# A change to a kernel

A Trainium2 kernel in raw Bass. Each change is traced through the code before it is run; then its result is given, and at the end why.

## The inputs

The reference program's inputs, by name, type and shape:

~~~text
x: float32 [8, 128, 512]
ctx_4096: float32 [8, 128, 512]
mask_BxSxS2_bk0: bool [8, 128, 128]
L0_attn_conv_w: float32 [3, 512, 384]
L0_attn_conv_b: float32 [384]
L0_attn_wq: float32 [128, 16, 64]
L0_attn_bq: float32 [16, 64]
L0_attn_wk: float32 [128, 16, 64]
L0_attn_bk: float32 [16, 64]
L0_attn_wv: float32 [128, 16, 64]
L0_attn_bv: float32 [16, 64]
L0_attn_wo: float32 [16, 64, 128]
L0_attn_bo: float32 [128]
L0_attn_proj_w: float32 [128, 512]
L0_attn_proj_b: float32 [512]
L0_xattn_position_bias: float32 [32, 128, 128]
L0_xattn_ln_weight: float32 [512]
L0_xattn_w_q: float32 [4096, 512]
L0_xattn_w_k: float32 [4096, 512]
L0_xattn_w_v: float32 [4096, 512]
L0_xattn_w_out: float32 [512, 4096]
L0_ffn_A: float32 [8, 16, 512]
L0_ffn_B: float32 [8, 512, 16]
L0_ffn_Wr: float32 [8, 512]
L0_ffn_br: float32 [8]
~~~

## The kernel

This version passes the check below. Parts that the changes do not touch are left out, as marked.

~~~python
from contextlib import ExitStack
import concourse.bass as bass
from concourse import mybir
F32 = mybir.dt.float32
F32R = mybir.dt.float32r
BF16 = mybir.dt.bfloat16
I32 = mybir.dt.int32
U8 = mybir.dt.uint8
ALU = mybir.AluOpType
ACT = mybir.ActivationFunctionType
AX_X = mybir.AxisListType.X
P = 128
B = 8
D = 512
KT = D // P
TOK = B * P
HALF = TOK // 2
HB = B // 2
PAIRS = 8
ITEMS = 2 * PAIRS
XH = 32
GROUP = 4
GROUPS = XH // GROUP
E = 8
R = 16
PROJ_I = 10
# ... lines 27 to 29 left out
EPS = 1e-5
# ... lines 31 to 33 left out
RING = 4
N_CONV = CONV * KT
WO_AT, PROJ_AT, CTX_AT = 6, 8, 9
# ... lines 37 to 42 stand in the diff
    with ExitStack() as ctx:
        def sb(name, shape, dt=F32):
            return ctx.enter_context(nc.sbuf_tensor(name, shape, dt))
        def sem(name):
            return ctx.enter_context(nc.semaphore(name))
        r_a = sb("r_a", [P, 8192], F32R)
        r_x = sb("r_x", [P, 2 * KT * B * PAD], F32R)
# ... lines 50 to 54 left out
        xpad_r = r_x[:, :].rearrange("p (s k b t) -> p s k b t", s=2, k=KT, b=B)
# ... lines 56 to 60 left out
        xt_r = r_x[:, 0:2 * KT * TOK].rearrange("p (s k t) -> p s k t", s=2, k=KT)
# ... lines 62 to 64 left out
        acc = sb("acc", [P, B, D])
        vals = sb("vals", [P, 2, HB, D])
        va = vals[:, :, :, :].rearrange("p u b c -> p (u b c)").rearrange("p (b c) -> p b c", b=HB)
        qt = sb("qt", [P, HALF])
        kt_ = sb("kt", [P, HALF])
        sc = sb("sc", [P, 2, 2, HB, P])
        scb = sc[:, 0, 0, :, :]
        pt = sb("pt", [P, 2, HALF])
        hb = [sc[:, 0, 1, :, :].rearrange("p b k -> p (b k)"), sc[:, 1, 0, :, :].rearrange("p b k -> p (b k)"),
# ... lines 74 to 76 left out
        projb_b, lnw_b = bmrow[:, 0, :], bmrow[:, 1, :]
        maskb = sb("maskb", [P, B, P], BF16)
        mask_u = sb("mask_u", [P, B, P], U8)
        anyv = sb("anyv", [P, B])
# ... lines 81 to 84 left out
        cb = sb("cb", [P, 3])
        bqs, bks, bvs, bos = sb("bqs", [P, PAIRS]), sb("bks", [P, PAIRS]), sb("bvs", [P, PAIRS]), sb("bos", [P, 1])
        aws = sb("aws", [P, KT, P + E])
        bws = sb("bws", [P, D])
        brs = sb("brs", [P, E])
        st = sb("st", [P, B, 6])
        mv = sb("mv", [P, B, 2])
# ... lines 92 to 98 stand in the diff
        scratch = sb("scratch", [P, 1])
        lg = sb("lg", [P, HB, E])
        lmx = sb("lmx", [P, HB])
        lsum = sb("lsum", [P, HB])
        lr = sb("lr", [P, HB])
        scw = sb("scw", [P, HB, E])
        bank = [ctx.enter_context(nc.psum_tensor(f"bank{i}", [P, 512], F32)) for i in range(8)]
        S2, T2, PVB, J0, J1, Y = bank[0:2], bank[2:4], bank[4], bank[5], bank[6], bank[7]
# ... lines 107 to 112 stand in the diff
        cst_ld, mask_ld, lnw_ld = sem("cst_ld"), sem("mask_ld"), sem("lnw_ld")
        w_ld = [sem(f"w_ld{i}") for i in range(RING)]
        pb_ld = [sem(f"pb_ld{h}") for h in range(GROUP)]
        w_hi, w_lo = sem("w_hi"), sem("w_lo")
        tap_ld = [sem(f"tap_ld{t}") for t in range(CONV)]
# ... lines 118 to 125 stand in the diff
        s_mm, s_max, s_exp, s_rcp, s_norm = sem("s_mm"), sem("s_max"), sem("s_exp"), sem("s_rcp"), sem("s_norm")
        t_mm, pt_even, pt_odd, pv_mm, o_hi, o_lo, wo_mm, y_hi, y_lo, pj_mm, pj_add = (
            sem("t_mm"), sem("pt_even"), sem("pt_odd"), sem("pv_mm"), sem("o_hi"), sem("o_lo"), sem("wo_mm"),
            sem("y_hi"), sem("y_lo"), sem("pj_mm"), sem("pj_add"))
        xv_mm, xv_sb, xq_mm, xq_sb, xk_mm, xk_sb = (
            sem("xv_mm"), sem("xv_sb"), sem("xq_mm"), sem("xq_sb"), sem("xk_mm"), sem("xk_sb"))
        xs_mm, xs_max, xs_exp, xs_rcp, xs_norm, bm_rdy = (
            sem("xs_mm"), sem("xs_max"), sem("xs_exp"), sem("xs_rcp"), sem("xs_norm"), sem("bm_rdy"))
        xt_mm, xp_sb, xpv_mm, xo_hi, xo_lo, xo_mm, xo_add = (
            sem("xt_mm"), sem("xp_sb"), sem("xpv_mm"), sem("xo_hi"), sem("xo_lo"), sem("xo_mm"), sem("xo_add"))
# ... lines 136 to 141 stand in the diff
                   va[:, :, :].rearrange("p b c -> p (b c)")[:, 0:KT * CC],
                   va[:, :, :].rearrange("p b c -> p (b c)")[:, KT * CC:2 * KT * CC]]
        tap_r = r_c[:, :].rearrange("p (s t c) -> p s t c", s=2, t=CONV)
        staged = []
        for m, w in enumerate((wq, wk, wv)):
            for s in range(2):
                c = slice(s * D, s * D + D)
# ... lines 149 to 169 left out
        def _(sp):
            def load_static(pos, src, cols):
                if pos >= RING:
                    sp.wait_ge(w_lo, pos - RING + 1)
                dst = ring[:, slot_of(pos), 0:cols]
                if len(src.shape) == 3:
                    dst = dst.rearrange("p (j c) -> p j c", j=src.shape[1])
                sp.dma_start(dst, src).then_inc(w_ld[slot_of(pos)], 16)
            xv_ = x.rearrange("b t d -> t b d")
            sp.dma_start(acc[:, 0:HB, :], xv_[:, 0:HB, :]).then_inc(x_ld[0], 16)
            for t in range(CONV):
                sp.dma_start(tap_raw[t].rearrange("p (k c) -> p k c", k=KT), cw_v[:, t, :, :]).then_inc(tap_ld[t], 16)
            sp.dma_start(acc[:, HB:B, :], xv_[:, HB:B, :]).then_inc(x_ld[1], 16)
# ... lines 183 to 189 left out
            with sp.Fori(0, GROUPS - 1) as g:
                for j in range(PER_GROUP):
                    m, h, _, _ = group_item(j)
                    if m == "q":
                        sp.wait_ge(bm_rdy, 8 * g + 4 + h + 1)
                        sp.dma_start(pb[:, h, :], pos_v((g + 1) * GROUP, h)).then_inc(pb_ld[h], 16)
                    pos = G0 + PER_GROUP + j
                    sp.wait_ge(w_lo, PER_GROUP * g + pos - RING + 1)
                    src = xw[m][bass.ds((g + 1) * GROUP + h, 1), :, :].rearrange("a p c -> (a p) c")
                    sp.dma_start(ring[:, slot_of(pos), :], src).then_inc(w_ld[slot_of(pos)], 16)
            for b in range(B):
                sp.wait_ge(f_add, b + 1)
                sp.dma_start(out[b], acc[:, b, :]).then_inc(out_st, 16)
            sp.wait_ge(out_st, 16 * B)
        @block.gpsimd
        def _(pool):
            def split_hi(pos, dst, cols):
                pool.wait_ge(w_ld[slot_of(pos)], 16 * (pos // RING + 1))
                nc.gpsimd.tensor_copy(dst, ring[:, slot_of(pos), 0:cols]).then_inc(w_hi, 1)
# ... lines 209 to 217 left out
            for p_ in range(WO_AT + 2):
                _, hi, _, cols = staged[p_]
                split_hi(p_, hi, cols)
            pool.wait_ge(cst_ld, 16 * N_CST)
            pool.wait_ge(xn_rdy, B)
            for b in range(B):
                nc.gpsimd.tensor_tensor(acc[:, b, :], acc[:, b, :], projb_b, ALU.add).then_inc(projb_add, 1)
            pool.wait_ge(cv_mm, 6)
            for p_ in range(PROJ_AT, G0):
                _, hi, _, cols = staged[p_]
                split_hi(p_, hi, cols)
            pool.wait_ge(mask_ld, 16)
            nc.gpsimd.tensor_scalar(maskb[:, :, :], mask_u[:, :, :], 1.0, -MASKED, ALU.subtract, ALU.mult)\
                .then_inc(mask_rdy, 1)
            def bias_mask(c, q):
                h, n = q % GROUP, q // GROUP % 2
                pool.wait_ge(pb_ld[h], 16 * c[1] + 16)
                nc.gpsimd.tensor_tensor(bm[:, q % 2, :, :], maskb[:, HB * n:HB * n + HB, :],
                                        pb[:, h, :].unsqueeze(1).broadcast_to((P, HB, P)), ALU.add)\
                    .then_inc(bm_rdy, 1)
            pool.wait_ge(mask_rdy, 1)
            pool.wait_ge(projb_add, B)
# ... lines 240 to 246 stand in the diff
                for q in range(1, 9):
                    c = 8 * g + q
                    if not last or q < 7:
                        pool.wait_ge(xs_max, 4 * c)
                        bias_mask((c + 1, g + (q + 1) // 8), (q + 1) % 8)
            with pool.Fori(0, GROUPS - 1) as g:
                group(g, False)
            group(GROUPS - 1, True)
        @block.scalar
        def _(act):
            def split_hi(pos):
                act.wait_ge(w_ld[slot_of(pos)], 16 * (pos // RING + 1))
                nc.scalar.activation(group_item(pos - G0)[2], ring[:, slot_of(pos), :], ACT.Copy).then_inc(w_hi, 1)
            def tile_hi(b):
                act.wait_ge(tp_mm, b + 1)
                nc.scalar.activation(xpad_r[:, 0, :, b, 1:1 + P],
                                     bank[b % 2][:, :].rearrange("p (k t) -> p k t", k=KT), ACT.Copy)\
                    .then_inc(xt_hi, 1)
            for t in range(CONV):
                act.wait_ge(tap_ld[t], 16)
                nc.scalar.activation(tap_r[:, 0, t, :], tap_raw[t], ACT.Copy).then_inc(tap_hi, 1)
# ... lines 268 to 273 left out
            for dst, src in small:
                act.dma_start(dst, src).then_inc(cst_ld, 16)
            act.dma_start(lnw_b, lnw.partition_broadcast(P)).then_inc(lnw_ld, 16)
            act.dma_start(mask_u[:, :, :], mask.rearrange("b q k -> q b k")).then_inc(mask_ld, 16)
# ... lines 278 to 289 left out
            for j in range(2, 5):
                conv_hi(j)
            def kh_out(i):
# ... lines 293 to 298 stand in the diff
                for e in range(2):
                    if e == 1 and i + 1 < ITEMS:
                        kh_out(i + 1)
# ... lines 302 to 314 stand in the diff
                    nc.scalar.activation(yt_r[:, 0, n * HALF:(n + 1) * HALF], Y[:, :], ACT.Identity,
                                         bias=bos[:, 0:1]).then_inc(y_hi, 1)
                if i == ITEMS:
                    act.wait_ge(xv_mm, 1)
                    nc.scalar.copy(vals[:, 0, 0, :], J0[:, :]).then_inc(xv_sb, 1)
                if 1 <= i <= ITEMS:
                    act.wait_ge(pv_mm, i)
                    p_ = (i - 1) % PAIRS
                    nc.scalar.activation(ot_r[:, (i - 1) % 2, 0, :], PVB[:, :], ACT.Identity,
                                         bias=bvs[:, p_:p_ + 1]).then_inc(o_hi, 1)
                if i % PAIRS == 0 and i < ITEMS:
# ... lines 326 to 362 stand in the diff
                    nc.scalar.copy(qt[:], J0[:, :]).then_inc(xq_sb, 1)
                if back:
                    act.wait_ge(xt_mm, c)
                    nc.scalar.copy(pt[:, 0, :], TX[:, :]).then_inc(xp_sb, 1)
# ... lines 367 to 372 stand in the diff
                if front:
                    for b in range(HB):
                        act.wait_ge(xs_max, 4 * c + b + 1)
                        t = scb[:, b, :]
                        nc.scalar.activation(t, t, ACT.Exp, scale=-1.0, bias=nmx[:, 0, b:b + 1],
                                             accum_out=sums[:, 0, b:b + 1]).then_inc(xs_exp, 1)
                    if front != "last":
                        act.wait_ge(xv_mm, c + 5)
# ... lines 381 to 391 stand in the diff
                act.wait_ge(tp_mm, 2 * B + b + 1)
                nc.scalar.copy(vals[:, 0, b % HB, :], TURN[b][:, :]).then_inc(xt_hi, 1)
            def gates(n):
                act.wait_ge(lg_rdy, n + 1)
                nc.scalar.activation(lg[:, :, :], lg[:, :, :], ACT.Exp).then_inc(lg_exp, 1)
            def turned(n):
# ... lines 398 to 400 left out
                nc.scalar.copy(kt_[:], GT[n][:, :]).then_inc(gt_sb, 1)
# ... lines 402 to 413 left out
        def _(dve):
            done = [0]
            def link(ins):
                done[0] += 1
                ins.then_inc(dve_seq, 1)
                dve.wait_ge(dve_seq, done[0])
# ... lines 420 to 423 left out
            def split_static(a, z):
                for p_ in range(a, z):
                    if p_ < G0:
                        _, hi, lo, cols = staged[p_]
                        split_lo(p_, 0, hi, lo, cols)
                    else:
                        _, _, hi, lo = group_item(p_ - G0)
                        split_lo(p_, 0, hi, lo, D)
            def rsqrt(cols):
                v, r, t = ve[:, cols], rs[:, cols], nt[:, cols]
                link(nc.vector.tensor_scalar(r.bitcast(I32), v.bitcast(I32), 1, None, ALU.logical_shift_right))
                link(nc.vector.tensor_scalar(r.bitcast(I32), r.bitcast(I32), -1.0, float(0x5F3759DF), ALU.mult, ALU.add))
                for _ in range(3):
# ... lines 437 to 449 stand in the diff
                cols = slice(HB * n, HB * n + HB)
                link(nc.vector.tensor_scalar(ve[:, cols], mv[:, cols, 1], EPS, None, ALU.add))
                rsqrt(cols)
# ... lines 453 to 468 stand in the diff
                    .then_inc(tap_lo, 1)
            def conv_rest(j):
                n, m = divmod(j, 3)
                t = slice(n * HALF, (n + 1) * HALF)
                dve.wait_ge(cv_hi, j + 1)
                nc.vector.scalar_tensor_tensor(qkv_r[:, 1, m, t], CB[j][:, :], cb[:, m:m + 1],
                                               qkv_r[:, 0, m, t].bitcast(F32), ALU.add, ALU.subtract)\
# ... lines 476 to 482 stand in the diff
            for b in range(2, HB + 2):
                norm_lo(b - 2)
                if b < HB:
                    norm_tile(b)
# ... lines 487 to 493 stand in the diff
            conv_rest(0)
            norm_lo(4)
            norm_tile(6)
# ... lines 497 to 505 left out
            def qh_out(i):
                dve.wait_ge(qh_mm, i + 1)
                nc.vector.tensor_scalar(qt[:], J0[:, :], bqs[:, i % PAIRS:i % PAIRS + 1], 0.125,
                                        ALU.add, ALU.mult).then_inc(qh_sb, 1)
            def group_rest(a, z):
                split_static(G0 + a, G0 + z)
# ... lines 512 to 521 stand in the diff
                    for k in range(8):
                        e, b = divmod(k, HB)
                        nc.vector.tensor_tensor_reduce(
                            sc[:, i % 2, e, b, :], S2[e][:, b * P:(b + 1) * P], causal[:], -1.0, BIG,
                            ALU.add, ALU.min, nmx[:, i % 2, k:k + 1]).then_inc(s_max, 1)
                if 1 <= i <= ITEMS:
                    dve.wait_ge(t_mm, i)
                    nc.vector.tensor_copy(pt[:, 1, :], T2[1][:, :]).then_inc(pt_odd, 1)
                if i + 1 < ITEMS:
                    qh_out(i + 1)
                if i < ITEMS:
                    for e in range(2):
                        k = slice(4 * e, 4 * e + 4)
                        dve.wait_ge(s_exp, 8 * i + 4 * e + 4)
                        nc.vector.reciprocal(rinv[:, k], sums[:, i % 2, k]).then_inc(s_rcp, 1)
                        dve.wait_ge(s_rcp, 2 * i + e + 1)
                        t = sc[:, i % 2, e, :, :]
                        nc.vector.tensor_tensor(t, t, rinv[:, k].unsqueeze(2).broadcast_to((P, HB, P)), ALU.mult)\
# ... lines 540 to 549 stand in the diff
                    dve.wait_ge(y_hi, n + 1)
                    nc.vector.scalar_tensor_tensor(yt_r[:, 1, t], Y[:, :], bos[:, 0:1],
                                                   yt_r[:, 0, t].bitcast(F32), ALU.add, ALU.subtract)\
                        .then_inc(y_lo, 1)
                if 1 <= i <= ITEMS:
                    p_, u = (i - 1) % PAIRS, (i - 1) % 2
                    dve.wait_ge(o_hi, i)
                    nc.vector.scalar_tensor_tensor(ot_r[:, u, 1, :], PVB[:, :], bvs[:, p_:p_ + 1],
                                                   ot_r[:, u, 0, :].bitcast(F32), ALU.add, ALU.subtract)\
                        .then_inc(o_lo, 1)
                if i % PAIRS == 0 and i < ITEMS:
                    for m in range(1, B, 2):
                        dve.wait_ge(va_mm, i + m + 1)
                        nc.vector.tensor_copy(va[:, m // 2, D:2 * D], J1[:, :]).then_inc(va_odd, 1)
# ... lines 564 to 604 stand in the diff
                    nc.vector.tensor_tensor(r_o[:, 1, :], TX[:, :], r_o[:, 0, :].bitcast(F32), ALU.subtract)\
                        .then_inc(xo_lo, 1)
                if front:
                    n = q // GROUP % 2
                    dve.wait_ge(xs_mm, c + 1)
                    dve.wait_ge(bm_rdy, c + 1)
                    nc.vector.memset(scratch[:], 0.0)
                    for b in range(HB):
                        nc.vector.tensor_tensor_reduce(
                            scb[:, b, :], SX[:, b * P:(b + 1) * P], bm[:, q % 2, b, :], -1.0, BIG,
                            ALU.add, ALU.min, nmx[:, 0, b:b + 1]).then_inc(xs_max, 1)
                    dve.wait_ge(xs_exp, 4 * c + 4)
                    nc.vector.reciprocal(rinv[:, 0:HB], sums[:, 0, 0:HB]).then_inc(xs_rcp, 1)
                    dve.wait_ge(xs_rcp, 2 * c + 1)
                    nc.vector.tensor_tensor(rinv[:, 0:HB], rinv[:, 0:HB], anyv[:, HB * n:HB * n + HB], ALU.mult)\
                        .then_inc(xs_rcp, 1)
                    dve.wait_ge(xs_rcp, 2 * c + 2)
# ... lines 622 to 638 stand in the diff
                    pos = G0 + PER_GROUP + j
                    _, _, hi, low = group_item(j)
                    dve.wait_ge(w_ld[slot_of(pos)], 16 * (pos // RING + 1) + PER_GROUP // RING * 16 * g)
                    nc.vector.tensor_copy(hi, ring[:, slot_of(pos), :]).then_inc(w_hi, 1)
                    split_lo(pos, base, hi, low, D)
                for q in range(1, 9):
# ... lines 645 to 654 left out
                        split("k", h)
                    if q % GROUP == 0:
                        add_out(c, q // GROUP - 1)
# ... lines 658 to 665 stand in the diff
                        dve.wait_ge(tp_mm, 2 * B + j + 1)
                    centre(hb[j], b).then_inc(xn_rdy, 1)
            def route(n):
                dve.wait_ge(ad_mm, n + 1)
                link(nc.vector.tensor_tensor(lg[:, :, :], ROUTE[n][:, 0:HB * E].rearrange("p (b e) -> p b e", b=HB),
                                             brs[:].unsqueeze(1).broadcast_to((P, HB, E)), ALU.add))
                link(nc.vector.tensor_reduce(lmx[:], lg[:, :, :], AX_X, ALU.max))
                nc.vector.tensor_tensor(lg[:, :, :], lg[:, :, :], lmx[:].unsqueeze(2).broadcast_to((P, HB, E)),
                                        ALU.subtract).then_inc(lg_rdy, 1)
                dve.wait_ge(lg_exp, n + 1)
                link(nc.vector.tensor_reduce(lsum[:], lg[:, :, :], AX_X, ALU.add))
                link(nc.vector.reciprocal(lr[:], lsum[:]))
# ... lines 678 to 683 stand in the diff
                    .then_inc(g_rdy, 1)
            def finish(b):
                dve.wait_ge(f_mm, b + 1)
                nc.vector.tensor_tensor(acc[:, b, :], acc[:, b, :], FB[b % HB][:, :], ALU.add).then_inc(f_add, 1)
            for q in range(1, 9):
                c = 8 * (GROUPS - 1) + q
                quarter(c, q, True, q < 8)
                if q == 8:
                    route(0)
# ... lines 693 to 701 stand in the diff
            route(1)
            for b in range(HB, B):
                finish(b)
        @block.tensor
        def _(pe):
            def three(dst, a, w, first=True, last=True):
# ... lines 708 to 710 left out
            def tile_turn(k, src, dst):
                pe.wait_ge(xn_rdy, k + 1)
                for kt in range(KT):
                    ins = nc.tensor.transpose(dst[:, kt * P:(kt + 1) * P], src[:, kt * P:(kt + 1) * P], ident[:])
                ins.then_inc(tp_mm, 1)
            def first_turn(b):
                if b >= 2:
                    pe.wait_ge(xt_lo, b - 1)
                tile_turn(b, pt[:, b % 2, :], bank[b % 2])
            def conv(n, m, j):
                t, kt = divmod(j, KT)
                ins = three(CB[3 * n + m][:, :].rearrange("p (b t) -> p b t", b=HB),
# ... lines 723 to 725 left out
                if j == N_CONV - 1:
                    ins.then_inc(cv_mm, 1)
# ... lines 728 to 730 left out
            pe.wait_ge(xt_lo, HB)
            for m in range(3):
                for j in range(N_CONV):
                    if m == 0 and j % KT == 0:
                        pe.wait_ge(tap_lo, j // KT + 1)
# ... lines 736 to 738 left out
            pe.wait_ge(xt_lo, B)
# ... lines 740 to 742 left out
            def xvalues(dst, b):
                for kt in range(KT):
                    ins = three(dst, lambda s: ct_r[:, s, kt, b * P:(b + 1) * P],
                                lambda s: w_r["v"][:, s, kt, :], kt == 0, kt == KT - 1)
                ins.then_inc(xv_mm, 1)
# ... lines 748 to 761 left out
            for i in range(ITEMS + 2):
                if i < ITEMS:
# ... lines 764 to 767 left out
                    for b in range(HB):
                        for e in range(2):
                            t, h = slice(b * P, (b + 1) * P), slice(64 * e, 64 * e + 64)
                            ins = nc.tensor.matmul(S2[e][:, t], qt[h, t], kt_[h, t], start=True, stop=True)
                    ins.then_inc(s_mm, 1)
                if 1 <= i <= ITEMS:
                    for e in range(2):
                        pe.wait_ge(s_norm, 2 * i - 1 + e)
                        for b in range(HB):
                            ins = nc.tensor.transpose(T2[e][:, b * P:(b + 1) * P], sc[:, (i - 1) % 2, e, b, :], ident[:])
                    ins.then_inc(t_mm, 1)
                if i + 1 < ITEMS:
                    if i in (PROJ_I + 1, PROJ_I + 2):
                        pe.wait_ge(pj_add, 2 * (i - PROJ_I))
# ... lines 782 to 797 left out
                if i == ITEMS:
                    pe.wait_ge(w_lo, G0 + GROUP)
                    xvalues(J0[:, :], 0)
                if 1 <= i <= ITEMS:
                    p_ = (i - 1) % PAIRS
                    pe.wait_ge(pt_even, i)
                    pe.wait_ge(pt_odd, i)
                    for b in range(HB):
                        for e in range(2):
                            ins = nc.tensor.matmul(PVB[64 * e:64 * e + 64, b * P:(b + 1) * P],
                                                   va[:, b, p_ * P + 64 * e:p_ * P + 64 * e + 64],
                                                   pt[:, e, b * P:(b + 1) * P], start=True, stop=True)
                    ins.then_inc(pv_mm, 1)
                if i % PAIRS == 0 and i < ITEMS:
                    n = i // PAIRS
                    for m in range(B):
# ... lines 814 to 818 left out
                        three((J0, J1)[m % 2][:, :], lambda s: qkv_r[:, s, 2, b * P:(b + 1) * P],
                              lambda s: wqkv_r[:, s, 2, m % 2 * D:(m % 2 + 1) * D]).then_inc(va_mm, 1)
                if i == ITEMS:
                    xvalues(J1[:, :], 1)
                if i in (PROJ_I, PROJ_I + 1):
                    if i == PROJ_I:
                        pe.wait_ge(y_lo, 1)
                        pe.wait_ge(w_lo, PROJ_AT + 1)
# ... lines 827 to 836 stand in the diff
            def xproj(dst, m, h, n):
                src = xt_r if m == "q" else ct_r
                for kt in range(KT):
                    ins = three(dst, lambda s: w_r[m][:, s, h, kt * P:(kt + 1) * P],
                                lambda s: src[:, s, kt, n * HALF:(n + 1) * HALF], kt == 0, kt == KT - 1)
                return ins
            def quarter(g, q, back, front):
# ... lines 844 to 847 left out
                if front:
# ... lines 849 to 852 left out
                    if front == "last" and q == 7:
                        pe.wait_ge(xt_hi, 2 * B + 2)
                    xproj(J0[:, :], "q", h, n).then_inc(xq_mm, 1)
                if back:
                    pe.wait_ge(xs_norm, c)
                    for b in range(HB):
                        ins = nc.tensor.transpose(TX[:, b * P:(b + 1) * P], scb[:, b, :], ident[:])
                    ins.then_inc(xt_mm, 1)
                if front:
# ... lines 862 to 868 stand in the diff
                    for b in range(HB):
                        t = slice(b * P, (b + 1) * P)
                        ins = nc.tensor.matmul(TX[:, t], vals[:, np_, b, hp * P:(hp + 1) * P], pt[:, 0, t],
                                               start=True, stop=True)
                    ins.then_inc(xpv_mm, 1)
                if front:
                    pe.wait_ge(xq_sb, c + 1)
                    pe.wait_ge(xk_sb, c + 1)
                    for b in range(HB):
                        t = slice(b * P, (b + 1) * P)
                        ins = nc.tensor.matmul(SX[:, t], qt[:, t], kt_[:, t], start=True, stop=True)
                    ins.then_inc(xs_mm, 1)
                    if front != "last":
                        if q == GROUP:
                            pe.wait_ge(w_lo, at + PER_GROUP + GROUP)
                        xvalues(J0[:, :], HB * (1 - n) + h)
# ... lines 885 to 926 stand in the diff
                ins.then_inc(ad_mm, 1)
            def combine(n):
                pe.wait_ge(g_rdy, n + 1)
                for j in range(HB):
                    ins = nc.tensor.transpose(GT[n][:, j * P:(j + 1) * P], bmrow[:, n, j * P:(j + 1) * P], ident[:])
                ins.then_inc(gt_mm, 1)
# ... lines 933 to 938 left out
            for q in range(1, 9):
                quarter(GROUPS - 1, q, True, False if q == 8 else "last" if q >= GROUP else True)
            combine(0)
            for b in range(HB, B):
# ... lines 943 to 950 stand in the diff
    import numpy as _np
    import concourse.bacc as _bacc
    from concourse import mybir as _mybir
# ... lines 954 to 989 left out
~~~

## The check

Each version is built for the chip and then run in the instruction-level simulator with its race detector on. The run must end, and the outputs must be finite and agree with the reference within bounds. A version can fail by a data race, a semaphore race, a deadlock, NaN or inf, wrong values, a read of memory that it has not written, or a refusal by the build. The simulator fills memory that was never written with NaN and refuses most reads of bytes that still belong to an earlier tile.

## Change 1, to the kernel above

~~~diff
--- before.py
+++ after.py
@@ -37,6 +37,7 @@
 G0 = CTX_AT + 2 * KT
 PER_GROUP = 4 * GROUP
 SLOT = {"v": [0, 1, 2, 3], "q": [4, 6, 9, 12], "k": [5, 7, 10, 13], "o": [8, 11, 14, 15]}
+FIRST_SPLITS = [(8, 11), (11, 14), (14, 16)]
 ORDER = sorted((i, m, h) for m, s in SLOT.items() for h, i in enumerate(s))
 def decoder_layer(nc, x, ctx_t, mask, conv_w, conv_b, wq, wk, wv, bq, bk, bv, wo, bo, proj_w, proj_b,
                   pos, lnw, xq, xk, xv, xo, aw, bw, br, out):
@@ -92,7 +93,7 @@
         ve = sb("ve", [P, B])
         rs = sb("rs", [P, B])
         nt = sb("nt", [P, B])
-        msq = sb("msq", [P, B])
+        r1, mr, u1 = sb("r1", [P, B]), sb("mr", [P, B]), sb("u1", [P, B])
         nmx = sb("nmx", [P, 2, 8])
         sums = sb("sums", [P, 2, 8])
         rinv = sb("rinv", [P, 8])
@@ -107,6 +108,7 @@
         OB, SX, TX = bank[0:4], bank[4], bank[7]
         CB = [bank[2], bank[3], bank[4], bank[0], bank[1], bank[7]]
         LOW, ROUTE, GT, FB = [J0, bank[2]], [J1, bank[3]], [bank[4], bank[0]], [J0, J1, bank[7], bank[4]]
+        XB = [bank[0], bank[1], bank[0], bank[1]] + bank[0:4]
         TURN = [J0, J1] * 2 + [bank[0], bank[1]] * 2
         PJ = [J0, J1, J0, J1, bank[2], bank[3], bank[4], bank[7]]
         x_ld = [sem(f"x_ld{n}") for n in range(2)]
@@ -118,8 +120,8 @@
         tap_hi, tap_lo = sem("tap_hi"), sem("tap_lo")
         id_rdy, cz_rdy, pads_rdy, projb_add, mask_rdy, any_rdy = (
             sem("id_rdy"), sem("cz_rdy"), sem("pads_rdy"), sem("projb_add"), sem("mask_rdy"), sem("any_rdy"))
-        xn_rdy, tp_mm, xt_hi, xt_lo, h_rdy, sq_rdy = (
-            sem("xn_rdy"), sem("tp_mm"), sem("xt_hi"), sem("xt_lo"), sem("h_rdy"), sem("sq_rdy"))
+        xn_rdy, tp_mm, xt_hi, xt_lo, h_rdy, st_rdy = (
+            sem("xn_rdy"), sem("tp_mm"), sem("xt_hi"), sem("xt_lo"), sem("h_rdy"), sem("st_rdy"))
         cv_mm, cv_hi, cv_lo = sem("cv_mm"), sem("cv_hi"), sem("cv_lo")
         qh_mm, kh_mm, qh_sb, kh_sb = sem("qh_mm"), sem("kh_mm"), sem("qh_sb"), sem("kh_sb")
         va_mm, va_even, va_odd = sem("va_mm"), sem("va_even"), sem("va_odd")
@@ -136,6 +138,7 @@
         ad_mm, lg_rdy, lg_exp, g_rdy, gt_mm, gt_sb, f_mm, f_add, out_st = (
             sem("ad_mm"), sem("lg_rdy"), sem("lg_exp"), sem("g_rdy"), sem("gt_mm"), sem("gt_sb"), sem("f_mm"),
             sem("f_add"), sem("out_st"))
+        low_mm = sem("low_mm")
         dve_seq = sem("dve_seq")
         cw_v = conv_w.rearrange("t (k p) c -> p t k c", p=P)
         tap_raw = [sc[:, :, :, :, :].rearrange("p u e b k -> p (u e b k)")[:, 0:KT * CC],
@@ -240,7 +243,8 @@
             bias_mask((0, 0), 0)
             for b in range(B):
                 pool.wait_ge(h_rdy, b + 1)
-                nc.gpsimd.tensor_tensor(acc[:, b, :], acc[:, b, :], hb[b % HB], ALU.add).then_inc(xo_add, 1)
+                nc.gpsimd.tensor_scalar(acc[:, b, :], acc[:, b, :], r1[:, b:b + 1], mr[:, b:b + 1],
+                                        ALU.mult, ALU.subtract).then_inc(xo_add, 1)
             pool.wait_ge(xn_rdy, 2 * B)
             bias_mask((1, 0), 1)
             def group(g, last):
@@ -293,6 +297,9 @@
                 act.wait_ge(kh_mm, i + 1)
                 nc.scalar.activation(kt_[:], J1[:, :], ACT.Identity, bias=bks[:, i % PAIRS:i % PAIRS + 1])\
                     .then_inc(kh_sb, 1)
+            def pt_out(i):
+                act.wait_ge(t_mm, i)
+                nc.scalar.copy(pt[:, 0, :], T2[0][:, :]).then_inc(pt_even, 1)
             kh_out(0)
             conv_hi(5)
             for i in range(ITEMS + 2):
@@ -302,13 +309,14 @@
                     if i < ITEMS:
                         for b in range(HB):
                             k = 4 * e + b
+                            if k == 2 and i >= 1:
+                                pt_out(i)
                             act.wait_ge(s_max, 8 * i + k + 1)
                             t = sc[:, i % 2, e, b, :]
                             nc.scalar.activation(t, t, ACT.Exp, scale=-1.0, bias=nmx[:, i % 2, k:k + 1],
                                                  accum_out=sums[:, i % 2, k:k + 1]).then_inc(s_exp, 1)
-                    if e == 0 and 1 <= i <= ITEMS:
-                        act.wait_ge(t_mm, i)
-                        nc.scalar.copy(pt[:, 0, :], T2[0][:, :]).then_inc(pt_even, 1)
+                    elif i == ITEMS and e == 0:
+                        pt_out(i)
                 if i - 2 in (PAIRS - 1, ITEMS - 1):
                     n = (i - 2) // PAIRS
                     act.wait_ge(wo_mm, i - 1)
@@ -326,37 +334,30 @@
                     for m in range(0, B, 2):
                         act.wait_ge(va_mm, i + m + 1)
                         nc.scalar.copy(va[:, m // 2, 0:D], J0[:, :]).then_inc(va_even, 1)
-                if i == ITEMS - 1:
+                if i in (ITEMS - 2, ITEMS - 1):
                     act.wait_ge(kh_mm, ITEMS)
-                    for s in range(GROUP):
-                        split_hi(G0 + s)
+                    for s in range(2):
+                        split_hi(G0 + 2 * (i - ITEMS + 2) + s)
             def value(b):
                 act.wait_ge(xv_mm, b + 1)
                 nc.scalar.copy(vals[:, 0, b, :], (J0, J1)[b % 2][:, :]).then_inc(xv_sb, 1)
-            def square(b):
-                act.wait_ge(h_rdy, b + 1)
-                nc.scalar.activation(xt_r[:, 0, :, b * P:(b + 1) * P],
-                                     hb[b % HB].rearrange("p (k t) -> p k t", k=KT), ACT.Square,
-                                     accum_out=msq[:, b:b + 1]).then_inc(sq_rdy, 1)
             def xtile_hi(b):
                 act.wait_ge(tp_mm, B + b + 1)
                 nc.scalar.activation(xt_r[:, 0, :, b * P:(b + 1) * P],
-                                     bank[b % 2][:, :].rearrange("p (k t) -> p k t", k=KT), ACT.Copy)\
+                                     XB[b][:, :].rearrange("p (k t) -> p k t", k=KT), ACT.Copy)\
                     .then_inc(xt_hi, 1)
             def first_quarters_split(a, z):
                 act.wait_ge(wo_mm, ITEMS)
                 for j in range(a, z):
                     split_hi(G0 + j)
             value(1)
-            for b in range(HB):
-                square(b)
+            first_quarters_split(4, 8)
+            xtile_hi(0)
+            xtile_hi(1)
             value(2)
+            xtile_hi(2)
+            xtile_hi(3)
             value(3)
-            first_quarters_split(4, 6)
-            for b in range(HB):
-                xtile_hi(b)
-            for b in range(HB, B):
-                square(b)
             def quarter(c, q, back, front):
                 if front:
                     act.wait_ge(xq_mm, c + 1)
@@ -367,6 +368,9 @@
                 if front:
                     act.wait_ge(xk_mm, c + 1)
                     nc.scalar.copy(kt_[:], J1[:, :]).then_inc(xk_sb, 1)
+                if isinstance(c, int) and c == 1:
+                    for b in range(HB, B):
+                        xtile_hi(b)
                 if back:
                     act.wait_ge(xpv_mm, c)
                     nc.scalar.activation(r_o[:, 0, :], TX[:, :], ACT.Copy).then_inc(xo_hi, 1)
@@ -381,11 +385,12 @@
                         u = (q // GROUP + 1) % 2
                         nc.scalar.copy(vals[:, u, q % GROUP, :], J0[:, :]).then_inc(xv_sb, 1)
             quarter(0, 0, False, True)
-            first_quarters_split(6, 9)
-            for b in range(HB, B):
-                xtile_hi(b)
-            first_quarters_split(9, PER_GROUP)
-            with act.Fori(0, GROUPS - 1) as g:
+            first_quarters_split(*FIRST_SPLITS[0])
+            for q in range(1, 9):
+                quarter(q, q, True, True)
+                if q < len(FIRST_SPLITS):
+                    first_quarters_split(*FIRST_SPLITS[q])
+            with act.Fori(1, GROUPS - 1) as g:
                 for q in range(1, 9):
                     quarter(8 * g + q, q, True, True)
             def atile(b):
@@ -437,13 +442,10 @@
                     link(nc.vector.tensor_tensor(t, r, r, ALU.mult))
                     link(nc.vector.scalar_tensor_tensor(t, t, -0.5, v, ALU.mult, ALU.mult))
                     link(nc.vector.scalar_tensor_tensor(r, t, 1.5, r, ALU.add, ALU.mult))
-            def sums_of(n):
-                for b in range(HB * n, HB * n + HB):
-                    ins = nc.vector.bn_stats(st[:, b, :], acc[:, b, :])
-                return ins
-            def moments(n, stats=True):
-                if stats:
-                    link(sums_of(n))
+            def stats(b):
+                nc.vector.bn_stats(st[:, b, :], acc[:, b, :]).then_inc(st_rdy, 1)
+            def moments(n, turn=1):
+                dve.wait_ge(st_rdy, B * turn + HB * (n + 1))
                 for b in range(HB * n, HB * n + HB):
                     ins = nc.vector.bn_aggr(mv[:, b, :], st[:, b, :])
                 link(ins)
@@ -453,16 +455,16 @@
             def centre(dst, b):
                 return nc.vector.tensor_scalar(dst, acc[:, b, :], mv[:, b, 0:1], rs[:, b:b + 1],
                                                ALU.subtract, ALU.mult)
-            def tile_lo(k, dst, hi):
+            def tile_lo(k, dst, hi, src):
                 dve.wait_ge(xt_hi, k + 1)
-                src = bank[k % 2][:, :].rearrange("p (k t) -> p k t", k=KT)
+                src = src[:, :].rearrange("p (k t) -> p k t", k=KT)
                 nc.vector.tensor_tensor(dst, src, hi.bitcast(F32), ALU.subtract).then_inc(xt_lo, 1)
             def norm_tile(b):
                 if b >= 2:
                     dve.wait_ge(tp_mm, b - 1)
                 centre(pt[:, b % 2, :], b).then_inc(xn_rdy, 1)
             def norm_lo(b):
-                tile_lo(b, xpad_r[:, 1, :, b, 1:1 + P], xpad_r[:, 0, :, b, 1:1 + P])
+                tile_lo(b, xpad_r[:, 1, :, b, 1:1 + P], xpad_r[:, 0, :, b, 1:1 + P], bank[b % 2])
             def tap_rest(t):
                 dve.wait_ge(tap_hi, t + 1)
                 nc.vector.tensor_tensor(tap_r[:, 1, t, :], tap_raw[t], tap_r[:, 0, t, :].bitcast(F32), ALU.subtract)\
@@ -476,7 +478,9 @@
                     .then_inc(cv_lo, 1)
             dve.wait_ge(pads_rdy, 1)
             dve.wait_ge(x_ld[0], 16)
-            moments(0)
+            for b in range(HB):
+                stats(b)
+            moments(0, 0)
             norm_tile(0)
             norm_tile(1)
             tap_rest(0)
@@ -487,7 +491,9 @@
             tap_rest(1)
             tap_rest(2)
             dve.wait_ge(x_ld[1], 16)
-            moments(1)
+            for b in range(HB, B):
+                stats(b)
+            moments(1, 0)
             norm_tile(4)
             norm_tile(5)
             dve.wait_ge(cst_ld, 16 * N_CST)
@@ -512,10 +518,39 @@
             def project_add(b):
                 dve.wait_ge(pj_mm, b + 1)
                 nc.vector.tensor_tensor(acc[:, b, :], acc[:, b, :], PJ[b][:, :], ALU.add).then_inc(pj_add, 1)
+            def rms(n):
+                cols = slice(HB * n, HB * n + HB)
+                v, r = mv[:, cols, 1], rs[:, cols]
+                nc.vector.tensor_scalar(r1[:, cols], r, 1.0, None, ALU.add)
+                nc.vector.tensor_tensor(mr[:, cols], mv[:, cols, 0], r, ALU.mult)
+                link(nc.vector.tensor_tensor(u1[:, cols], r, r, ALU.mult))
+                link(nc.vector.tensor_tensor(ve[:, cols], u1[:, cols], v, ALU.mult))
+                link(nc.vector.tensor_scalar(ve[:, cols], ve[:, cols], EPS, None, ALU.add))
+                link(nc.vector.tensor_copy(u1[:, cols], r))
+                rsqrt(cols)
+                link(nc.vector.tensor_tensor(u1[:, cols], u1[:, cols], r, ALU.mult))
+            def row_out(b):
+                j = b % HB
+                if b == 3:
+                    dve.wait_ge(pv_mm, ITEMS)
+                if b == 0:
+                    dve.wait_ge(lnw_ld, 16)
+                if b >= HB:
+                    dve.wait_ge(tp_mm, B + j + 1)
+                nc.vector.tensor_scalar(hb[j], acc[:, b, :], mv[:, b, 0:1], u1[:, b:b + 1],
+                                        ALU.subtract, ALU.mult).then_inc(h_rdy, 1)
+                dve.wait_ge(h_rdy, b + 1)
+                nc.vector.tensor_tensor(hb[j], hb[j], lnw_b, ALU.mult).then_inc(xn_rdy, 1)
+            def xtile_rest(b):
+                t = slice(b * P, (b + 1) * P)
+                tile_lo(B + b, xt_r[:, 1, :, t], xt_r[:, 0, :, t], XB[b])
             qh_out(0)
             conv_rest(5)
             dve.wait_ge(id_rdy, 2)
             dve.wait_ge(projb_add, B)
+            dve.wait_ge(mask_ld, 16)
+            nc.vector.tensor_reduce(anyv[:], mask_u[:, :, :], AX_X, ALU.max).then_inc(any_rdy, 1)
+            dve.wait_ge(any_rdy, 1)
             for i in range(ITEMS + 2):
                 if i < ITEMS:
                     dve.wait_ge(s_mm, i + 1)
@@ -540,10 +575,14 @@
                             .then_inc(s_norm, 1)
                         if e == 0 and 1 <= i <= G0 - PROJ_AT:
                             split_static(PROJ_AT + i - 1, PROJ_AT + i)
+                        if PROJ_I + 2 <= i < PROJ_I + 4:
+                            row = 2 * (i - PROJ_I - 2) + e
+                            dve.wait_ge(pj_add, row + 1)
+                            stats(row)
+                        if i == ITEMS - 1:
+                            group_rest(e, e + 1)
                 if i == ITEMS:
-                    moments(0, stats=False)
-                    for j in range(HB - 1):
-                        centre(hb[j], j).then_inc(h_rdy, 1)
+                    moments(0)
                 if i - 2 in (PAIRS - 1, ITEMS - 1):
                     n = (i - 2) // PAIRS
                     t = slice(n * HALF, (n + 1) * HALF)
@@ -564,41 +603,23 @@
                 if i in (PROJ_I, PROJ_I + 1):
                     project_add(2 * (i - PROJ_I))
                     project_add(2 * (i - PROJ_I) + 1)
-                if i == PROJ_I + 3:
-                    dve.wait_ge(pj_add, HB)
-                    link(sums_of(0))
                 if i == ITEMS - 1:
-                    group_rest(0, GROUP)
+                    group_rest(2, GROUP)
                 if i == ITEMS:
-                    centre(hb[3], 3).then_inc(h_rdy, 1)
+                    rms(0)
+                    row_out(0)
+                    row_out(1)
+                    xtile_rest(0)
+                    row_out(2)
+                    xtile_rest(1)
+                    row_out(3)
+            group_rest(4, 8)
+            xtile_rest(2)
+            xtile_rest(3)
             for b in range(HB, B):
                 project_add(b)
-            dve.wait_ge(pj_add, B)
-            dve.wait_ge(lnw_ld, 16)
-            def scale_rows(n):
-                cols = slice(HB * n, HB * n + HB)
-                dve.wait_ge(sq_rdy, HB * (n + 1))
-                link(nc.vector.tensor_scalar(ve[:, cols], msq[:, cols], 1.0 / D, EPS, ALU.mult, ALU.add))
-                rsqrt(cols)
-                for j in range(HB):
-                    b = HB * n + j
-                    dve.wait_ge(xo_add, b + 1)
-                    nc.vector.scalar_tensor_tensor(hb[j], hb[j], rs[:, b:b + 1], lnw_b,
-                                                   ALU.mult, ALU.mult).then_inc(xn_rdy, 1)
-            def xtile_rest(b):
-                t = slice(b * P, (b + 1) * P)
-                tile_lo(B + b, xt_r[:, 1, :, t], xt_r[:, 0, :, t])
-            scale_rows(0)
-            for b in range(HB):
-                xtile_rest(b)
-            group_rest(4, 6)
-            moments(1)
-            for j in range(HB):
-                dve.wait_ge(tp_mm, B + j + 1)
-                centre(hb[j], HB + j).then_inc(h_rdy, 1)
-            dve.wait_ge(mask_ld, 16)
-            nc.vector.tensor_reduce(anyv[:], mask_u[:, :, :], AX_X, ALU.max).then_inc(any_rdy, 1)
-            dve.wait_ge(any_rdy, 1)
+                dve.wait_ge(pj_add, b + 1)
+                stats(b)
             def quarter(c, q, back, front):
                 if back:
                     dve.wait_ge(xo_hi, c)
@@ -622,17 +643,18 @@
                     nc.vector.tensor_tensor(scb, scb, rinv[:, 0:HB].unsqueeze(2).broadcast_to((P, HB, P)), ALU.mult)\
                         .then_inc(xs_norm, 1)
             def add_out(c, n):
-                dve.wait_ge(xo_mm, c)
+                last = isinstance(c, int) and c > XH * 2 - 8
+                if not last or n == 0:
+                    dve.wait_ge(xo_mm, c)
                 for b in range(HB):
+                    if last and n == 1:
+                        dve.wait_ge(xo_mm, c + b)
                     a = acc[:, HB * n + b, :]
                     nc.vector.tensor_tensor(a, a, OB[b][:, :], ALU.add).then_inc(xo_add, 1)
-            quarter(0, 0, False, True)
-            group_rest(6, 9)
-            scale_rows(1)
-            for b in range(HB, B):
-                xtile_rest(b)
-            group_rest(9, PER_GROUP)
-            with dve.Fori(0, GROUPS - 1) as g:
+                    if last:
+                        dve.wait_ge(xo_add, B * GROUPS + HB * n + b + 1)
+                        stats(HB * n + b)
+            def group(g):
                 base = PER_GROUP * g
                 def split(m, s):
                     j = SLOT[m][s]
@@ -658,8 +680,21 @@
                     if 5 <= q:
                         dve.wait_ge(xo_mm, c)
                         split("o", h - 1)
+                    if isinstance(g, int) and q < len(FIRST_SPLITS):
+                        group_rest(*FIRST_SPLITS[q])
+            moments(1)
+            quarter(0, 0, False, True)
+            rms(1)
+            group_rest(*FIRST_SPLITS[0])
+            for b in range(HB, B):
+                row_out(b)
+            for b in range(HB, B):
+                xtile_rest(b)
+            group(0)
+            with dve.Fori(1, GROUPS - 1) as g:
+                group(g)
             def centre_half(n):
-                moments(n)
+                moments(n, 2)
                 for j in range(HB):
                     b = HB * n + j
                     if n:
@@ -678,6 +713,7 @@
                 link(nc.vector.tensor_scalar(lr[:], lr[:], 2.0 * E, None, ALU.mult))
                 link(nc.vector.tensor_tensor(scw[:, :, :], lg[:, :, :], lr[:].unsqueeze(2).broadcast_to((P, HB, E)),
                                              ALU.mult))
+                dve.wait_ge(low_mm, n + 1)
                 gates = scw[:, :, :].rearrange("p b e -> p (b e)").unsqueeze(2).broadcast_to((P, HB * E, R))
                 nc.vector.tensor_tensor(bmrow[:, n, :].rearrange("p (m r) -> p m r", r=R),
                                         LOW[n][:, :].rearrange("p (m r) -> p m r", r=R), gates, ALU.mult)\
@@ -693,9 +729,7 @@
                 if q % GROUP == 0:
                     add_out(c, q // GROUP - 1)
                 if q == 5:
-                    dve.wait_ge(xo_add, B * GROUPS + HB)
                     centre_half(0)
-            dve.wait_ge(xo_add, B + B * GROUPS)
             centre_half(1)
             for b in range(HB):
                 finish(b)
@@ -827,10 +861,17 @@
                     for m in range(2):
                         pe.wait_ge((qh_sb, kh_sb)[m], i + 2)
                         project(2 * (i - PROJ_I) + m)
+            def second_turn(b):
+                tile_turn(B + b, hb[b % HB], XB[b])
             pe.wait_ge(xv_sb, 1)
             xvalues(J0[:, :], 2)
+            second_turn(0)
+            second_turn(1)
             pe.wait_ge(xv_sb, 2)
             xvalues(J1[:, :], 3)
+            for b in (2, 3):
+                pe.wait_ge(xt_lo, B + b - 1)
+                second_turn(b)
             pe.wait_ge(y_lo, 2)
             for b in range(HB, B):
                 project(b)
@@ -862,7 +903,11 @@
                     if n == 0:
                         pe.wait_ge(w_lo, at + SLOT["k"][h] + 1)
                     xproj(J1[:, :], "k", h, n).then_inc(xk_mm, 1)
+                if isinstance(c, int) and c == 1:
+                    for b in range(HB, B):
+                        second_turn(b)
                 if back and not front:
+                    router(0)
                     low_rank(0)
                 if back:
                     pe.wait_ge(xp_sb, c)
@@ -885,42 +930,38 @@
                     elif q in (6, 7):
                         adapter_turn(2 * q - 12)
                         adapter_turn(2 * q - 11)
-                if back and not front:
-                    router(0)
                 if back:
                     if q <= GROUP:
                         pe.wait_ge(w_lo, at + SLOT["o"][hp] + 1)
                     if hp == 0:
                         pe.wait_ge(xo_add, B * g + B + HB * (q // GROUP))
+                    if isinstance(c, int) and c == 1:
+                        pe.wait_ge(xt_lo, 2 * B)
                     pe.wait_ge(xo_lo, c)
                     for b in range(HB):
                         ins = three(OB[b][:, :], lambda s: r_o[:, s, b * P:(b + 1) * P],
                                     lambda s: w_r["o"][:, s, hp, :], hp == 0, hp == GROUP - 1)
-                    ins.then_inc(xo_mm, 1)
-            def second_turn(b):
-                if b % HB >= 2:
-                    pe.wait_ge(xt_lo, B + b - 1)
-                tile_turn(B + b, hb[b % HB], bank[b % 2])
-            for b in range(HB):
-                second_turn(b)
+                        if b == HB - 1 or not front:
+                            ins.then_inc(xo_mm, 1)
             pe.wait_ge(xt_lo, B + HB)
             pe.wait_ge(pj_add, B)
             quarter(0, 0, False, True)
-            for b in range(HB, B):
-                second_turn(b)
-            with pe.Fori(0, GROUPS - 1) as g:
+            for q in range(1, 9):
+                quarter(0, q, True, True)
+            with pe.Fori(1, GROUPS - 1) as g:
                 for q in range(1, 9):
                     quarter(g, q, True, True)
             def adapter_turn(b):
                 tile_turn(2 * B + b, hb[b % HB], TURN[b])
             def low_rank(n):
-                pe.wait_ge(xt_hi, 2 * B + HB * (n + 1))
                 for j in range(HB):
                     for kt in range(KT):
-                        nc.tensor.matmul(LOW[n][:, j * P:(j + 1) * P], vals[:, 0, j, kt * P:(kt + 1) * P],
-                                         aws[:, kt, 0:P], start=kt == 0, stop=kt == KT - 1)
+                        ins = nc.tensor.matmul(LOW[n][:, j * P:(j + 1) * P], vals[:, 0, j, kt * P:(kt + 1) * P],
+                                               aws[:, kt, 0:P], start=kt == 0, stop=kt == KT - 1)
+                ins.then_inc(low_mm, 1)
             def router(n):
                 for j in range(HB):
+                    pe.wait_ge(xt_hi, 2 * B + HB * n + j + 1)
                     for kt in range(KT):
                         ins = nc.tensor.matmul(ROUTE[n][:, j * E:(j + 1) * E], vals[:, 0, j, kt * P:(kt + 1) * P],
                                                aws[:, kt, P:P + E], start=kt == 0, stop=kt == KT - 1)
@@ -943,8 +984,8 @@
                 if b >= HB + 2:
                     pe.wait_ge(xt_hi, 2 * B + b - 1)
                 adapter_turn(b)
+            router(1)
             low_rank(1)
-            router(1)
             combine(1)
 N_CST = 9
 def kernel(**inputs):
~~~

### Trace

1. The hunks in order.
   - `FIRST_SPLITS`: weight splits (8,11), (11,14), (14,16).
   - `msq` becomes `r1`, `mr`, `u1`. `XB` is banks 0,1,0,1,0,1,2,3. `sq_rdy` becomes `st_rdy`. `low_mm` is new.
   - Pool: the residual is now `acc*r1 - mr`.
   - ACT: `pt_out` moves, `split_hi` spreads over i=14,15, `square` goes, `xtile_hi` moves, group 0 is unrolled.
   - DVE: `stats`, `moments`, `rms`, `row_out`, an earlier `anyv`, per-bank `add_out`, group 0 unrolled, and a `low_mm` wait.
   - PE: `second_turn` moves, `router(0)` precedes `low_rank(0)` with per-tile waits, and `xo_mm` counts per bank when `front` is false.

2. Are the `rms` formulas right? With r the first rsqrt, `r1 = r+1` and `mr = mean*r`. So `acc*r1 - mr = x + (x-mean)*r`, the old sum. `ve = r*r*v + EPS` is the mean square of the normed row plus EPS, and `u1` ends as r times the second rsqrt. `u1` and `ve` steps are linked; `r` is overwritten only after its linked copy. `h_rdy` comes from later DVE work, after `r1` and `mr` are written. The values match.

3. `st_rdy` counts. Turn 0 reaches 4 and 8. Turn 1 adds rows 0..3 at i=12,13 (12) and rows 4..7 after `project_add` (16). Turn 2 adds four at q=4 (20) and four at q=8 (24). `moments` waits `B*turn + HB*(n+1)`: 4, 8, 12, 16, 20, 24. All agree.

4. `pt_out(i)` after exps k=0,1. It waits `t_mm` i, which needs `s_norm` of item i-1 but none of item i's exps, so no cycle arises. The old reader of `pt[:,0]` is covered by `pv_mm` i-1, waited in the preceding trip. At i=16 the `elif` runs it once.

5. Can DVE block at i=16 in `xtile_rest(0)`? It waits `xt_hi` 9. ACT needs `wo_mm` 16, which PE gives at i=17 after `o_lo` 16, incremented before `row_out`. ACT then splits 4..7; SP's load of position 24 wants `w_lo` 21, reached by `group_rest(2, GROUP)`. PE turns tile 0 after `xn_rdy` 9. Tiles 2 and 3 wait `xt_lo` 9 and 10 before reusing banks 0 and 1. It progresses.

6. First-group splits. ACT's 8..10 need `w_lo` up to 24, given by `group_rest(4,8)`. PE at c=2 wants G0+11, met by (8,11); at c=3 it wants G0+14, met after DVE q=1. `o` slot 11 at c=2 is met too, because `SX` for c=2 is issued before the output matmul waits. No deadlock appears in the printed lines.

7. Tiles 4..7 at c=1 use banks 0..3. `pj_add` 8 and `xt_lo` 12 free them, and `xt_lo` 16 stands before the first `OB` matmul. `hb` reuse waits `tp_mm` 9..12, and the pool no longer reads `hb`. The layout of `yt_r` is left out, so its relation to the earlier `xt_r` writes cannot be settled here.

8. `xo_mm` at the tail: quarter 64 has `front` False, so banks give 64, 65, 66, 67, and DVE waits `c + b` likewise. `xo_add` stands at 64 before the last group, and the waits 64+4n+b+1 fit.

9. Now `router(0)`. In the old order `low_rank(0)` began with `pe.wait_ge(xt_hi, 2 * B + HB * (n + 1))`, i.e. 20, so all four adapter tiles were copied before J0 or J1 was rewritten. Now the first is `router(0)`, with `pe.wait_ge(xt_hi, 2 * B + HB * n + j + 1)`: j=0 waits only 17.
   What lies in the destination? `ROUTE` has J1 first. `TURN = [J0, J1] * 2 + ...` puts adapter tiles 1 and 3 in J1. PE issues `adapter_turn(2)` and `adapter_turn(3)` in quarter q=7, after its `SX` matmuls. ACT reads them by `nc.scalar.copy(vals[:, 0, b % HB, :], TURN[b][:, :])`, and copying tile 3 raises `xt_hi` to 20. The router matmul for j=0 writes `J1[:, 0:8]` at count 17, the first columns of tile 3.

10. Does another wait of quarter q=8 close this? Before the router, PE waits `xs_norm` 64 for the TX transposes. That value comes from DVE after `xs_exp` of c=63, inside ACT's quarter 7. ACT's copy of tile 3 cannot precede that quarter: the tile 3 transpose follows the `SX` matmul, which waits `xq_sb` 64 from the same quarter. So the copy lies after the exps, and `xs_norm` 64 says nothing of it. PE passed `xt_hi` 18 at q=7, which satisfies j=0 and j=1 and covers only tiles 0 and 1. The `low_rank(0)` write to J0 comes after the router's j=3 wait of 20, so it is safe. `router(1)` writes bank 3, and `TURN[4..7]` are banks 0 and 1, so that half is safe.

11. The access pair is therefore a TensorE write to J1 against a ScalarE read of J1 on all quadrants, with no ordering wait. The Trainium skill's PSUM page states that two engines on one bank and quadrant at once collide, and asks for a semaphore guard by bank. Even if ACT is usually quick enough, nothing orders the two accesses, so a race detector should object.

12. Weighing: formulas, counters and the unrolled group close. The unseen `yt_r` layout is only a doubt. The shown fault is the shortened wait before `router(0)`, which lets J1 be overwritten under the copy of adapter tile 3. The forecast is a data race on that PSUM bank.

Verdict before the run: it fails with a data race (chance of passing: 10 in 100).

### Result

The version failed with a data race.

~~~text
PsumBankConflict: PSUM bank conflict (core 0): PE WRITE(bank6) and the earlier Activation READ(bank6) both use PSUM bank 6, partitions 0-31, and nothing orders them: the earlier instruction is Activation instruction #816 and engine PE is only synchronized with Activation instructions through #814.
Prior Instruction I-1472 : ACT TensorCopy wait:S[tp_mm]>=20 out=[dt.float32@vals_set+1536:[[4096, 128], [1, 512]]] in=[dt.float32@bank6_set:[[512, 128], [1, 512]]]  update:S[xt_hi]++1
Current Instruction I-5905 :  PE Matmult wait:S[xt_hi]>=17 out=[dt.float32@bank6_set:[[512, 128], [1, 8]]] in=[dt.float32@aws_set+128:[[544, 128], [1, 8]], dt.float32@vals_set:[[4096, 128], [1, 128]]] start_tensor_calc=True stop_tensor_calc=False tile_size=(128, 128) tile_position=(0, 0) 
  Fi
~~~

## Trying a fix

Step 9 of the trace found this fault. `S[xt_hi]>=17` is the PE wait of `router(0)` for j=0. The ACT copy waiting `S[tp_mm]>=20` reads adapter tile 3 from bank6, which is J1, and itself raises `xt_hi` to 20. PE therefore needs 20 before its first write to that bank.

~~~diff
--- before.py
+++ after.py
@@ -908,4 +908,5 @@
                         second_turn(b)
                 if back and not front:
+                    pe.wait_ge(xt_hi, 2 * B + HB)
                     router(0)
                     low_rank(0)
~~~

Count 20 includes the copy of tile 3, so both J0 and J1 are free before the first router matmul. No new cycle arises, since `router(0)` already waits for 20 at j=3 and nothing it issues earlier feeds those copies. `router(1)` keeps its per-tile waits, because it writes bank 3 while its tiles lie in banks 0 and 1. The remaining risk is a second fault in the tail, after the point where the first run stopped. Chance of passing: 85 in 100.

The patched version passed the check.

The run confirms that the count of 20 removes the conflict and that no second fault shows in the simulator; the patched version was not run on a chip. The patch cures the fault. It gives up the overlap of the first three router matmul groups of n=0 with the remaining copies, and makes the per-tile waits redundant there. Moving `ROUTE[0]` out of `J1`, likely to `bank[4]`, might keep that overlap; it is untried.

## Why change 1 failed

The deciding rule, in the message and in the Trainium skill's PSUM page, is that two engines' accesses to one bank and quadrant must be ordered. Before the change, the full wait at the head of `low_rank(0)` protected the router as well. By that page an overlap on a chip raises PSUM_COLLISION and spoils the read. An early write would also overwrite the first columns of tile 3. Neither outcome was tried on a chip.

The trace in hindsight. The forecast before the first run was right. Step 9 decided it, and step 10 rightly excluded `xs_norm` 64 and the earlier `xt_hi` 18 as protection.

Step 6 gives a weak reason for `o` slot 11: what supplies it is `group_rest(11, 14)` after DVE q=1, and the base `at` stands in left-out lines. Step 7 left open how `yt_r`, whose layout is left out, relates to `xt_r`; the patched version keeps that arrangement and passes, which settles it for the simulator. The same pass bears out the counts of steps 3 to 8 there. The trace named no second fault.

To carry over. When a wait for all tiles is split into one per tile, or matmul groups are reordered around such a wait, check for each group which tiles may still sit unread in the PSUM bank that it writes; waiting only for the input tile does not free the destination bank.
